# A change to a kernel

A Trainium2 kernel in raw Bass. Each change is traced through the code before it is run; then its result is given, and at the end why.

## The inputs

From the reference program:

~~~python
kernel_name = 'mk_gps_d4_gnn_r8_b511d7'
~~~

The reference program's inputs, by name, type and shape:

~~~text
x: float32 [512, 768]
src: int32 [8704]
dst: int32 [8704]
edge_attr_256: float32 [8704, 256]
edge_type_3: int32 [8704]
edge_type_4: int32 [8704]
L0_gnn_Wn: float32 [768, 768]
L0_gnn_bn: float32 [768]
L0_gnn_We: float32 [768, 256]
L0_gnn_be: float32 [768]
L0_gnn_W1: float32 [3, 768, 1536]
L0_gnn_b1: float32 [3, 768]
L0_gnn_ln_g: float32 [3, 768]
L0_gnn_ln_b: float32 [3, 768]
L0_gnn_W2: float32 [3, 768, 768]
L0_gnn_b2: float32 [3, 768]
L0_gnn_Wqkv: float32 [2304, 768]
L0_gnn_bqkv: float32 [2304]
L0_gnn_Wo: float32 [768, 768]
L0_gnn_bo: float32 [768]
L0_mix_qkv_w: float32 [2304, 768]
L0_mix_qkv_b: float32 [2304]
L0_mix_proj_w: float32 [768, 768]
L0_mix_proj_b: float32 [768]
L0_mix_rf: float32 [256, 96]
L0_ffn_Ws: float32 [768, 8]
L0_ffn_bs: float32 [8]
L0_ffn_W1: float32 [8, 768, 384]
L0_ffn_b1: float32 [8, 384]
L0_ffn_W2: float32 [8, 384, 768]
L0_ffn_b2: float32 [8, 768]
L1_gnn_W1: float32 [3, 768, 768]
L1_gnn_q1: float32 [768, 4]
L1_gnn_k1: float32 [768, 4]
L1_gnn_b1: float32 [768]
L1_gnn_W2: float32 [3, 768, 768]
L1_gnn_q2: float32 [768, 1]
L1_gnn_k2: float32 [768, 1]
L1_gnn_b2: float32 [768]
L1_mix_W_qkv: float32 [768, 2304]
L1_mix_W_proj: float32 [768, 768]
L1_mix_b_proj: float32 [768]
L1_mix_gamma: float32 [768]
L1_mix_beta: float32 [768]
L1_mix_random_features: float32 [256, 64]
L1_ffn_in_weight: float32 [384, 768]
L1_ffn_in_bias: float32 [384]
L1_ffn_out_weight: float32 [384, 768]
L2_gnn_W1: float32 [4, 768, 768]
L2_gnn_root1: float32 [768, 768]
L2_gnn_b1: float32 [768]
L2_gnn_W2: float32 [4, 768, 768]
L2_gnn_root2: float32 [768, 768]
L2_gnn_b2: float32 [768]
L2_gnn_W3: float32 [4, 768, 768]
L2_gnn_root3: float32 [768, 768]
L2_gnn_b3: float32 [768]
L2_mix_w_qkv: float32 [768, 2304]
L2_mix_w_proj: float32 [768, 768]
L2_mix_b_proj: float32 [768]
L2_ffn_Wg: float32 [768, 8]
L2_ffn_W1: float32 [8, 768, 384]
L2_ffn_b1: float32 [8, 384]
L2_ffn_W2: float32 [8, 384, 768]
L2_ffn_b2: float32 [8, 768]
L3_gnn_W_fc: float32 [64, 64]
L3_gnn_attn_l: float32 [12, 64]
L3_gnn_attn_r: float32 [12, 64]
L3_gnn_W_res: float32 [64, 64]
L3_mix_w_qkv: float32 [768, 2304]
L3_mix_w_proj: float32 [768, 768]
L3_mix_b_proj: float32 [768]
L3_ffn_gate_weight: float32 [16, 768]
L3_ffn_Wg: float32 [16, 3072, 768]
L3_ffn_Wu: float32 [16, 3072, 768]
L3_ffn_Wd: float32 [16, 768, 3072]
L3_ffn_Ws_g: float32 [1536, 768]
L3_ffn_Ws_u: float32 [1536, 768]
L3_ffn_Ws_d: float32 [768, 1536]
~~~

## The kernel

This version passes the check below. Parts that the changes do not touch are left out, as marked.

~~~python
import numpy as np
import concourse.bass as bass
from concourse import mybir
from contextlib import ExitStack, contextmanager
STOP = 8
N, D, P = 512, 768, 128
E, EC = 8704, 8704 // 128
KC, NT = D // P, N // P
H8, D8 = 8, 96
M_RF = 256
SLOT, RING = 1024, 6
NB = 4
ME, MF = 8, 384
NE, CAP, FX = 16, 64, 3072
NPAIR = NE // 2
FB, FC = FX // 512, FX // P
XSLOT, XRING = KC * 512, 6
SHARED = 1536
# ... lines 19 to 36 left out
    at, out = 0, {}
# ... lines 38 to 44 left out
        self.sem, self.known, self.found = sem, dict(known), known
        self.n, self.loop, self.final = 0, None, bool(known)
    def tick(self, label=None):
        self.n += 1
        if label is not None:
            self.found[label] = (self.n, self.loop[0] if self.loop else None)
        return 1
    def now(self, ahead=0):
        if not self.loop:
            return self.n + ahead
        name, it = self.loop
        return it * self.known.get(("step", name), 1) + (self.n + ahead)
    def at(self, label, back=0):
        n, name = self.known[label] if self.final else (1, None)
        if name is None:
            return n
        step, times = self.known[("step", name)], self.known[("times", name)]
        if Tally.around and Tally.around[0] == name:
            return Tally.around[1] * step + (n - back * step)
        return n + (times - 1) * step
def program(nc, io, tables):
# ... lines 66 to 68 left out
    with ctx:
        def sb(name, shape, dt=f32):
            return ctx.enter_context(nc.sbuf_tensor(name, list(shape), dt))
# ... lines 72 to 74 left out
        CNT, A_, B_, C_, D_, XN_, T_, QK_, PQ_, XT_, WR_, E_, F_, END = (
            0, 32, 44, 56, 68, 80, 92, 108, 116, 124, 136, 160, 172, 184)
        mem = sb("mem", [P, END * KB])
        def area(kb, a, b, c=None, rows=P):
            size = a * b * (c or 1)
            v = mem[0:rows, int(kb * KB):int(kb * KB) + size]
            if c is None:
                return v.rearrange("p (a b) -> p a b", a=a)
            return v.rearrange("p (a b c) -> p a b c", a=a, b=b)
# ... lines 84 to 90 left out
        XT, XN = chunks(XT_), chunks(XN_)
# ... lines 92 to 105 left out
        probs, probs_t = area(T_, NT, N), area(T_ + 8, NT, N)
        att96, h96 = heads96(C_), heads96(D_)
        pq0, pk0, kv0 = area(PQ_, 2, N), area(PQ_ + 4, NT, M_RF), area(E_, 2, 2 * D8)
        pq1, pk1, kv1 = area(PQ_, 2, 2, N), area(E_, NT, M_RF), area(F_, 2, 2, 2 * P)
        ktok = area(E_, NT, P)
        scores = area(T_, 3, NT, N)
        weights_t = [area(84, NT, N), area(CNT + 24, NT, N)]
        weights_t3 = area(D_, 3, NT, N)
        krow = area(PQ_, 3, N, rows=12)
        mask = [area(E_ + 8 * r, NT, N) for r in range(3)]
        hidden = chunks(A_, 24)
        scale_row = chunks(T_, ME)
        comb_t = area(PQ_, 1, N, rows=ME)[:, 0, :]
        shared_hidden = chunks(T_, SHARED // P)
        weights_g = [area(CNT + 8, NT, N), area(CNT + 16, NT, N)]
# ... lines 121 to 132 stand in the diff
        ident, ones = sb("ident", [P, P]), sb("ones", [P, P])
# ... lines 134 to 139 stand in the diff
        one_row, shift_row = sb("one_row", [1, P], bf16), sb("shift_row", [1, N], bf16)
        down8 = sb("down8", [P, ME])
        stat = sb("stat", [P, 256])
        logit, comb, gate_exp = sb("logit", [P, NT, ME]), sb("comb", [P, NT, ME]), sb("gate_exp", [P, NT, ME])
        kv_diag = sb("kv_diag", [P, 2, P])
        slot_iota = sb("slot_iota", [P, CAP])
        slot_of, score_of = sb("slot_of", [P, NT, NE]), sb("score_of", [P, NT, NE])
        slot_score = sb("slot_score", [P, NPAIR * NE])
        bank = [ctx.enter_context(nc.psum_tensor(f"bank{i}", [P, 512], f32)) for i in range(8)]
        tally = {n: Tally(sem(n), tables.setdefault(n, {})) for n in
                 ("bank_full", "bank_free", "tile_free", "x_tile_free", "agg_done", "act_done", "dve_done", "pool_done")}
        bank_full, bank_free, tile_free, x_tile_free, agg_done, act_done, dve_done, pool_done = (tally[n] for n in tally)
        w_in = [sem(f"w_in{i}") for i in range(RING)]
        x_tile_in = [sem(f"x_tile_in{i}") for i in range(XRING)]
        x_in, cols_in, small_in, edge_in = sem("x_in"), sem("cols_in"), sem("small_in"), sem("edge_in")
        feat_in = [sem(f"feat_in{i}") for i in range(4)]
        onehot_ready, onehot_used = sem("onehot_ready"), sem("onehot_used")
        spilled = [sem(f"spilled{r}") for r in range(REL4 + 1)]
        reloaded, out_done = [sem("reloaded4"), sem("reloaded1")], sem("out_done")
        def col(name, i, rows=P):
            at = cols_at[name] + i
            if isinstance(i, int):
                return cols[0:rows, at:at + 1]
            return cols[0:rows, bass.ds(at, 1)]
# ... lines 164 to 181 left out
        def _(sp):
            sp.dma_start(XT, io["xT"]).then_inc(x_in, 16)
# ... lines 184 to 186 left out
            with sp.Fori(0, io["weights"].shape[0] // RING - 1) as i:
                for s in range(RING):
                    sp.wait_ge(tile_free.sem, i * RING + (s + 1))
# ... lines 190 to 198 left out
            sp.dma_start(io["out"], XT).then_inc(out_done, 16)
            sp.wait_ge(out_done, 16)
        @block.gpsimd
        def _(pool):
            for n in range(4):
                pool.dma_start(edge_i[:, n, :], io["edges"][n]).then_inc(edge_in, 16)
            for name, shape in SMALL:
                pool.dma_start(small[name][tuple(slice(None) for _ in shape)], io[name]).then_inc(small_in, 16)
# ... lines 207 to 219 left out
            nc.gpsimd.memset(ones[:, :], 1.0).then_inc(pool_done.sem, pool_done.tick("zeros"))
            pool.wait_ge(pool_done.sem, pool_done.at("zeros"))
            nc.gpsimd.affine_select(out=ident[:, :], in_=ident[:, :], compare_op=ALU.not_equal, fill=1.0,
                                                   base=0, pattern=[[-1, P]], channel_multiplier=1).then_inc(pool_done.sem, pool_done.tick("ident"))
            pool.wait_ge(pool_done.sem, pool_done.at("ident"))
# ... lines 225 to 268 left out
        def _(pe):
            state = {"tile": 0, "x_tile": 0, "pending": None}
            def mm(out, lhsT, rhs, start=True, stop=True, last=False, transpose=False):
                if transpose:
                    ins = nc.tensor.transpose(out, lhsT, ident[0:lhsT.shape[0], 0:lhsT.shape[0]])
                else:
                    ins = nc.tensor.matmul(out, lhsT, rhs, start=start, stop=stop)
                if state["pending"] and not last:
                    ins.then_inc(state["pending"].sem, state["pending"].tick())
                    state["pending"] = None
                return ins
            def open_bank():
                if bank_full.loop or bank_full.n >= NB:
                    pe.wait_ge(bank_free.sem, bank_full.now(1 - NB))
                return bank[bank_full.n % NB]
            def group(out, pairs, last=True):
                pairs = list(pairs)
                for n, (lhsT, rhs) in enumerate(pairs):
                    end = n == len(pairs) - 1
                    ins = mm(out, lhsT, rhs, n == 0, end, last and end)
                return ins
            def take_tile():
                t = state["tile"]
                value = 16 * (t // RING + 1)
                if tile_free.loop:
                    name, it = tile_free.loop
                    value = it * (16 * (tile_free.known.get(("step", name), RING) // RING)) + value
                pe.wait_ge(w_in[t % RING], value)
                state["tile"] += 1
                return t % RING
# ... lines 299 to 303 left out
            def linear(label, n_out, tiles, moving, ready=None, width=P, extra=None):
                total = sum(n for n, _ in tiles) + (extra is not None)
                for m in range(n_out):
                    out = open_bank()[0:width, :]
                    k = 0
                    for n, rows in tiles:
                        slot = take_tile()
                        for j in range(n):
                            if m == 0 and ready:
                                ready(k)
                            k += 1
                            ins = mm(out, ring[0:rows, slot, j * width:(j + 1) * width], moving(k - 1),
                                     k == 1, k == total, k == total)
                        if k < total - (extra is not None):
                            state["pending"] = tile_free
                    if extra is not None:
                        ins = mm(out, ring[0:ME, slot, KC * P:KC * P + P], extra, False, True, True)
                    state["pending"] = tile_free
                    ins.then_inc(bank_full.sem, bank_full.tick((label, m)))
            def to_tokens(label, source, ready=None):
                blocks = [(t, m) for t in range(NT) for m in range(KC)]
                for n in range(KC):
                    out = open_bank()
                    for j, (t, m) in enumerate(blocks[4 * n:4 * n + 4]):
                        if ready and t == 0:
                            ready(m)
                        ins = mm(out[:, j * P:(j + 1) * P], source[:, m, t * P:(t + 1) * P], None, last=j == 3, transpose=True)
                    ins.then_inc(bank_full.sem, bank_full.tick((label, n)))
# ... lines 332 to 341 left out
            def after(what, label, back=0):
                return lambda k: pe.wait_ge(what.sem, what.at((label, k), back))
# ... lines 344 to 351 left out
            of = lambda source: (lambda k: source[:, k, :])
            WHOLE, BY96 = [(KC, P)], [(H8, D8)]
# ... lines 354 to 387 left out
                        pe.wait_ge(act_done.sem, act_done.at(("group", n - 2)))
# ... lines 389 to 396 left out
            pe.wait_ge(act_done.sem, act_done.at(("group", len(GROUPS) * len(PACKED) - 2)))
# ... lines 398 to 408 left out
            def softmax_attention():
# ... lines 410 to 412 left out
                for h in range(H8):
# ... lines 414 to 426 left out
                    for c in range(NT):
                        out = open_bank()
                        for t in range(NT):
                            ins = mm(out[:, t * P:(t + 1) * P], probs[:, t, c * P:(c + 1) * P], None,
                                     last=t == NT - 1, transpose=True)
# ... lines 432 to 504 left out
                    ins.then_inc(bank_full.sem, bank_full.tick((tag, "scale", e)))
# ... lines 506 to 570 left out
            def weights_transposed(tag, h, r, buf):
                pe.wait_ge(dve_done.sem, dve_done.at((tag, "diag", h)))
                for c in range(NT):
                    out = open_bank()
                    for t in range(NT):
                        ins = mm(out[:, t * P:(t + 1) * P], scores[:, buf, t, c * P:(c + 1) * P], diag[h % 2][:, t, :],
                                 last=t == NT - 1)
                    ins.then_inc(bank_full.sem, bank_full.tick((tag, "weights_t", h, r, c)))
            def rgat(which, source, tiles, ready, q, k):
                tag, heads, relations = which
                rows = [tokens(a) for a in (A_, B_, C_)]
# ... lines 582 to 641 left out
            def rgcn_layer(tag, ready):
                x_rows = tokens(T_)
# ... lines 644 to 656 left out
            if STOP >= 1:
                linear("nodes0", KC, WHOLE, x_n, after(dve_done, "ln0"))
                linear("edge_part", KC, [(2, P)], of(edge_sum_t), lambda k: pe.wait_ge(bank_free.sem, bank_free.at(("edge_sum_t", k))))
# ... lines 660 to 662 left out
                with loop(pe, "gnn0", 3, (bank_full, tile_free, agg_done)):
                    to_tokens("tok0", chunks(A_), lambda m: pe.wait_ge(dve_done.sem, dve_done.at(("nodes", m), 1)))
# ... lines 665 to 675 left out
            if STOP >= 3:
# ... lines 677 to 679 left out
                rgat(RGAT2, of(h96), BY96, lambda k: pe.wait_ge(dve_done.sem, dve_done.at((("rgat1", "elu"), k))), small["q2"], small["k2"])
# ... lines 681 to 694 left out
            def graph_attention():
                ft_t, ft_rows = chunks(B_), tokens(A_)
                for m in range(KC):
                    pe.wait_ge(dve_done.sem, dve_done.at(("ln6", m)))
                    out = open_bank()
                    mm(out[:, :], small["fc"][:, :], XN[:, m, :], last=True).then_inc(bank_full.sem, bank_full.tick(("ft", m)))
                to_tokens("ft_rows", ft_t, after(bank_free, "ft"))
                for m in range(KC):
                    out = open_bank()
                    mm(out[:, :], small["res"][:, :], XN[:, m, :], last=True).then_inc(bank_full.sem, bank_full.tick(("res", m)))
# ... lines 705 to 707 left out
                def aggregated(h):
                    out = open_bank()
                    m = h // 2
                    for c in range(NT):
                        pe.wait_ge(bank_free.sem, bank_free.at((tag, "weights_t", h, 0, c)))
                        ins = mm(out[:, :], ft_rows[:, c, m * P:(m + 1) * P], weights_g[h % 2][:, c, :],
# ... lines 714 to 721 left out
                    if h:
                        aggregated(h - 1)
                aggregated(heads - 1)
            def experts():
                out = open_bank()
                all_of(dve_done, "ln7")
                ins = group(out[0:NE, :], [(small["L3_gate"][:, k, :], XN[:, k, :]) for k in range(KC)])
                ins.then_inc(bank_full.sem, bank_full.tick("x_logit"))
                linear("shared_up", 2 * SHARED // P, WHOLE, x_n)
                linear("shared_down", KC, WHOLE * 2, of(shared_hidden), after(dve_done, "shared_hidden"))
                state["pending"] = None
                while state["tile"] % RING:
                    take_tile()
                to_tokens("x_rows", XN)
                for label, n in (("slots", 2), ("score", 1)):
                    out = open_bank()
                    pe.wait_ge(dve_done.sem, dve_done.at("x_slots"))
                    for t in range(NT):
# ... lines 740 to 752 stand in the diff
                                [(place[:, t, p * P:(p + 1) * P], score_of[:, t, :]) for t in range(NT)], p == NPAIR - 1)
                ins.then_inc(bank_full.sem, bank_full.tick("x_slot_score"))
                for p in range(NPAIR):
                    out = open_bank()
                    for t in range(NT):
                        ins = mm(out[:, t * P:(t + 1) * P], place[:, t, p * P:(p + 1) * P], None, last=t == NT - 1, transpose=True)
                    ins.then_inc(bank_full.sem, bank_full.tick(("x_place_t", p)))
                while bank_full.n % NB:
                    out = open_bank()
                    mm(out[:, 0:P], ones[:, :], ident[:, :], last=True).then_inc(bank_full.sem, bank_full.tick())
# ... lines 763 to 769 stand in the diff
                            out = open_bank()
                            slots = [take_x_tile(pair, tiles) for e in range(2)]
                            for k in range(KC):
                                for e, rows in enumerate(half_rows):
                                    ins = mm(out[rows, :], x_pair[:, k, rows], x_ring[:, slots[e], k * 512:(k + 1) * 512],
                                             k == 0, k == KC - 1, k == KC - 1)
                                    if k == KC - 1 and e == 0:
                                        ins.then_inc(x_tile_free.sem, x_tile_free.tick())
                            state["pending"] = x_tile_free
                            ins.then_inc(bank_full.sem, bank_full.tick((kind, b)))
                    for b in range(FB):
                        out = open_bank()
                        pe.wait_ge(dve_done.sem, dve_done.at(("x_h", b)))
                        for c in range(4):
                            ins = nc.tensor.transpose(out[:, c * P:(c + 1) * P], x_hidden[:, b, c * P:(c + 1) * P], ident[:, :])
                            if state["pending"]:
                                ins.then_inc(state["pending"].sem, state["pending"].tick())
                                state["pending"] = None
                        ins.then_inc(bank_full.sem, bank_full.tick(("x_h_t", b)))
                    for half in range(2):
                        out = open_bank()
                        for j in range(3):
                            slots = [take_x_tile(pair, tiles) for e in range(2)]
                            for k in range(8):
                                c = 8 * j + k
                                pe.wait_ge(bank_free.sem, bank_free.at(("x_h_t", c // 4)))
                                for e, rows in enumerate(half_rows):
                                    ins = mm(out[rows, 0:D // 2], x_hidden_t[:, c, rows],
                                             x_ring[:, slots[e], k * (D // 2):(k + 1) * (D // 2)], c == 0, c == FC - 1, k == 7)
                                    if k == 7 and e == 0:
# ... lines 800 to 811 stand in the diff
                linear("xq", KC, WHOLE, x_n)
                linear("xk", KC, WHOLE, x_n)
                linear("xv", KC, WHOLE, x_n)
                linear("proj3", KC, WHOLE, of(chunks(T_)), after(dve_done, "xy"))
            if STOP >= 8:
                norm_sums("ln7", XT, after(dve_done, "proj3_x"))
                experts()
        @block.scalar
        def _(act):
            ev_reader = [None, None]
            def filled():
                return bank[bank_free.n % NB]
            def linear(label, n_out, dst, func=ACT.Identity, bias=None, width=P, scale=1.0, before=None):
                for m in range(n_out):
                    act.wait_ge(bank_full.sem, bank_free.now(1))
                    src = filled()
                    if before:
                        before(m)
                    how = {} if bias is None else {"bias": bias(m)}
                    nc.scalar.activation(dst(m), src[0:width, :], func, scale=scale, **how).then_inc(bank_free.sem, bank_free.tick((label, m)))
            def residual(label, bias=None):
                for m in range(KC):
                    act.wait_ge(bank_full.sem, bank_free.now(1))
                    src = filled()
                    if ev_reader[m % 2]:
                        act.wait_ge(dve_done.sem, dve_done.at(ev_reader[m % 2]))
                    how = {} if bias is None else {"bias": bias(m)}
                    nc.scalar.activation(EV[:, m % 2, :], src[:, :], ACT.Identity, **how).then_inc(bank_free.sem, bank_free.tick((label, m)))
                    ev_reader[m % 2] = (label + "_x", m)
# ... lines 841 to 844 left out
            def to_tokens(label, dst):
                flat = dst.rearrange("p t f -> p (t f)")
                for n in range(KC):
                    act.wait_ge(bank_full.sem, bank_free.now(1))
                    nc.scalar.activation(flat[:, n * 4 * P:(n + 1) * 4 * P], filled()[:, :], ACT.Identity).then_inc(
                        bank_free.sem, bank_free.tick((label, n)))
            def norm(label, values):
# ... lines 852 to 855 left out
                nc.scalar.activation(rstd[:, :], bank[6][:, :], ACT.Sqrt, scale=1.0 / D, bias=eps_col[:, :]).then_inc(
                    act_done.sem, act_done.tick((label, "std")))
            def of(dst):
                return lambda m: dst[:, m, :]
# ... lines 860 to 868 left out
            for t in range(NT):
                nc.scalar.activation(edge_sum[:, t, :], bank[4 + t][:, 0:256], ACT.Identity).then_inc(act_done.sem, act_done.tick("edge_sum"))
# ... lines 871 to 873 left out
            def unweighted(p):
                high = (fresh[1], fresh[3], cnt[1])[p]
                nc.scalar.activation(high, high, ACT.Identity, scale=1.0 / PACK).then_inc(act_done.sem, act_done.tick(("unweighted", p)))
            for p in range(len(PACKED)):
                for g, (_, stop) in enumerate(GROUPS):
# ... lines 879 to 886 left out
                    for c in range(NT):
                        nc.scalar.activation(high[:, c, :], banks[c][:, :], ACT.Identity, scale=1.0 / PACK, bias=round_col[:, :]).then_inc(
                            act_done.sem, act_done.tick(("rounded", n)))
                        nc.scalar.activation(group_sum[:, c, :], banks[c][:, :], ACT.Identity, bias=shift_col[:, :]).then_inc(
                            act_done.sem, act_done.tick(("group", n)))
                    act.wait_ge(act_done.sem, act_done.at(("rounded", n)))
                    nc.scalar.activation(high, high, ACT.Identity, scale=float(PACK), bias=unround_col[:, :]).then_inc(
# ... lines 894 to 902 left out
            def softmax_attention():
# ... lines 904 to 910 left out
                for h in range(H8):
                    for t in range(NT):
                        act.wait_ge(bank_full.sem, bank_free.now(1))
                        src = filled()
# ... lines 915 to 924 left out
            def performer96():
# ... lines 926 to 938 left out
                for h in range(H8):
# ... lines 940 to 952 left out
                    src = filled()
# ... lines 954 to 967 left out
                    nc.scalar.activation(scale_row[:, e, :], filled()[:, :], ACT.Identity).then_inc(bank_free.sem, bank_free.tick((tag, "scale", e)))
                linear((tag, "up1"), ME * MF // P - KC, lambda m: hidden[:, KC + m, :], func, lambda m: col(bias, KC + m))
                residual(tag)
            def performer64():
# ... lines 972 to 981 left out
                for p in range(KC):
# ... lines 983 to 994 left out
                    for s in range(2):
                        half = slice(64 * s, 64 * s + 64)
# ... lines 997 to 1007 left out
            def edge_scores(tag, heads, h, r, buf):
                act.wait_ge(bank_full.sem, bank_free.now(1))
                src = filled()
# ... lines 1011 to 1017 left out
            def rgat(which, xr):
# ... lines 1019 to 1032 left out
                for h in range(heads):
                    for r in range(relations):
                        n = relations * h + r
                        for c in range(NT):
                            dst = weights_t[n % 2] if tag == "rgat1" else weights_t3[:, r]
                            act.wait_ge(bank_full.sem, bank_free.now(1))
                            src = filled()
# ... lines 1040 to 1057 left out
                if tag == "rgat2":
                    for m in range(KC):
                        act.wait_ge(bank_full.sem, bank_free.now(1))
                        src = filled()
                        ev_free(m % 2, ("rgat2_x", m))
                        nc.scalar.activation(EV[:, m % 2, :], src[:, :], ACT.Identity, bias=col("L1_gnn_b2", m)).then_inc(bank_free.sem, bank_free.tick((tag, "out", m)))
            def elu_attention():
# ... lines 1065 to 1073 left out
                for p in range(KC):
# ... lines 1075 to 1079 left out
                    src = filled()
                    for s in range(2):
                        half = slice(64 * s, 64 * s + 64)
# ... lines 1083 to 1090 left out
                    src = filled()
# ... lines 1092 to 1103 left out
            if STOP >= 1:
# ... lines 1105 to 1108 left out
                with loop(act, "gnn0", 3, (bank_free, act_done)) as layer:
# ... lines 1110 to 1113 left out
                    for m in range(KC):
                        act.wait_ge(dve_done.sem, dve_done.at(("lnh", m)))
                        nc.scalar.activation(chunks(B_)[:, m, :], chunks(B_)[:, m, :], ACT.Relu, bias=col("L0_gnn_ln_b", layer * KC + m), scale=col("L0_gnn_ln_g", layer * KC + m)).then_inc(act_done.sem, act_done.tick(("relu0", m)))
# ... lines 1117 to 1140 left out
            def graph_attention():
# ... lines 1142 to 1153 left out
                def aggregated(h):
                    half = slice(64 * (h % 2), 64 * (h % 2) + 64)
                    act.wait_ge(bank_full.sem, bank_free.now(1))
                    nc.scalar.activation(chunks(D_)[half, h // 2, :], filled()[half, :], ACT.Identity).then_inc(
# ... lines 1158 to 1173 left out
            def feature_mix():
                for j, (name, dst) in enumerate((("xq", A_), ("xk", B_))):
                    for m in range(KC):
                        act.wait_ge(bank_full.sem, bank_free.now(1))
                        nc.scalar.activation(chunks(dst)[:, m, :], filled()[:, :], ACT.Identity, accum_out=stat[:, 6 * j + m:6 * j + m + 1]).then_inc(bank_free.sem, bank_free.tick((name, m)))
# ... lines 1179 to 1182 left out
                residual("proj3", bias_of("L3_mix_b_proj"))
            def experts():
                act.wait_ge(dve_done.sem, dve_done.at(("xy", KC - 1)))
                for s in range(XRING):
                    act.dma_start(x_ring[:, s, :], io["experts"][s]).then_inc(x_tile_in[s], 16)
                act.wait_ge(bank_full.sem, bank_free.now(1))
                src = filled()
                nc.scalar.activation(choose[:, 1, :], src[0:NE, :], ACT.Sigmoid)
                nc.scalar.activation(choose[:, 0, :], src[0:NE, :], ACT.Identity).then_inc(bank_free.sem, bank_free.tick("x_logit"))
                for m in range(SHARED // P):
                    act.wait_ge(bank_full.sem, bank_free.now(1))
                    nc.scalar.activation(shared_hidden[:, m, :], filled()[:, :], ACT.Silu).then_inc(bank_free.sem, bank_free.tick(("shared_gate", m)))
                    act.wait_ge(bank_full.sem, bank_free.now(1))
                    src = filled()
                    ev_free(m % 2, ("shared_hidden", m))
                    nc.scalar.activation(EV[:, m % 2, :], src[:, :], ACT.Identity).then_inc(bank_free.sem, bank_free.tick(("shared_up", m)))
                residual("shared")
                to_tokens("x_rows", x_rows)
# ... lines 1201 to 1210 stand in the diff
                    act.wait_ge(bank_full.sem, bank_free.now(1))
                    nc.scalar.activation(place_t[:, p, :], filled()[:, :], ACT.Identity).then_inc(bank_free.sem, bank_free.tick(("x_place_t", p)))
                while bank_free.n % NB:
                    own = slice((bank_free.n % NB) * P, (bank_free.n % NB + 1) * P)
                    act.wait_ge(bank_full.sem, bank_free.now(1))
                    nc.scalar.activation(mean[:, own], filled()[:, 0:P], ACT.Identity).then_inc(bank_free.sem, bank_free.tick())
                for n in range(2):
# ... lines 1218 to 1223 stand in the diff
                            bank_free.sem, bank_free.tick(("x_gate", b)))
                        act.wait_ge(bank_full.sem, bank_free.now(1))
                        src = filled()
                        if b >= 2:
                            act.wait_ge(dve_done.sem, dve_done.at(("x_h", b - 2)))
                        nc.scalar.activation(EV[:, b % 2, :], src[:, :], ACT.Identity).then_inc(
                            bank_free.sem, bank_free.tick(("x_up", b)))
                    for b in range(FB):
                        act.wait_ge(bank_full.sem, bank_free.now(1))
                        nc.scalar.activation(x_hidden_t[:, 4 * b:4 * b + 4, :], filled()[:, :].rearrange("p (c s) -> p c s", c=4),
                                             ACT.Identity).then_inc(bank_free.sem, bank_free.tick(("x_h_t", b)))
                    for half in range(2):
                        act.wait_ge(bank_full.sem, bank_free.now(1))
                        src = filled()
# ... lines 1238 to 1247 stand in the diff
                feature_mix()
            if STOP >= 8:
                norm("ln7", XN)
                experts()
        @block.vector
        def _(dve):
            v = nc.vector
            def add_up(label, x, m):
                if 1 <= m < KC - 1:
                    dve.wait_ge(dve_done.sem, dve_done.now())
                    v.tensor_tensor(mean[:, :], x[:, 0, :] if m == 1 else mean[:, :], x[:, m, :], ALU.add).then_inc(
                        dve_done.sem, dve_done.tick((label, "part")))
            def norm(label, src, dst):
                dve.wait_ge(agg_done.sem, agg_done.at((label, "sum")))
                for k in range(KC):
                    v.scalar_tensor_tensor(dst[:, k, :], bank[7][:, :], -1.0 / D, src[:, k, :], ALU.mult, ALU.add).then_inc(
                        dve_done.sem, dve_done.tick((label, "d", k)))
                dve.wait_ge(act_done.sem, act_done.at((label, "std")))
                v.reciprocal(rstd[:, :], rstd[:, :]).then_inc(dve_done.sem, dve_done.tick())
                dve.wait_ge(dve_done.sem, dve_done.now())
                for k in range(KC):
                    v.tensor_tensor(dst[:, k, :], dst[:, k, :], rstd[:, :], ALU.mult).then_inc(dve_done.sem, dve_done.tick((label, k)))
            def residual(label, full=None, before=None):
                for m in range(KC):
                    dve.wait_ge(bank_free.sem, bank_free.at((full or label, m)))
                    v.tensor_tensor(XT[:, m, :], XT[:, m, :], EV[:, m % 2, :], ALU.add).then_inc(dve_done.sem, dve_done.tick((label + "_x", m)))
                    if before:
                        add_up(before, XT, m)
# ... lines 1276 to 1283 left out
            v.tensor_copy(slot_iota[:, :], iota_i[:, 0:CAP]).then_inc(dve_done.sem, dve_done.tick())
            v.tensor_copy(edge_f[:, 0:2, :], edge_i[:, 0:2, :]).then_inc(dve_done.sem, dve_done.tick())
            for p, (first, second) in enumerate(PACKED):
# ... lines 1287 to 1291 left out
                v.tensor_tensor(edge_f[:, 2 + p, :], edge_f[:, 2 + p, :], edge_f[:, 5, :], ALU.add).then_inc(
# ... lines 1293 to 1315 left out
            for r in range(REL4):
# ... lines 1317 to 1319 left out
                else:
                    v.tensor_tensor(EV[:, 1, :], EV[:, 1, :], degree[r], ALU.add).then_inc(dve_done.sem, dve_done.tick())
# ... lines 1322 to 1330 left out
            for c in range(NT):
                own = slice(c * P, (c + 1) * P)
                v.tensor_tensor(EV[:, 0, own], ident[:, :], EV[:, 1, own], ALU.mult).then_inc(dve_done.sem, dve_done.tick())
# ... lines 1334 to 1394 left out
                    dve.wait_ge(bank_free.sem, bank_free.at((tag, "scale", e)))
# ... lines 1396 to 1537 left out
            if STOP >= 5:
                norm("ln4", XT, XN)
                elu_attention()
                with loop(dve, "rgcn", 2, (dve_done,)):
                    dve.wait_ge(bank_free.sem, bank_free.at((("rgcn", "out"), KC - 1)))
                    for m in range(KC):
                        v.tensor_copy(XN[:, m, :], chunks(T_)[:, m, :]).then_inc(dve_done.sem, dve_done.tick((("rgcn", "x"), m)))
# ... lines 1545 to 1547 left out
            def graph_attention():
# ... lines 1549 to 1552 left out
                def joined(m):
                    x = chunks(D_)[:, m, :]
                    dve.wait_ge(bank_free.sem, bank_free.at((tag, "agg", 2 * m + 1)))
                    v.tensor_tensor(x, x, chunks(C_)[:, m, :], ALU.add).then_inc(dve_done.sem, dve_done.tick())
                    dve.wait_ge(dve_done.sem, dve_done.now())
                    v.scalar_tensor_tensor(XT[:, m, :], x, 0.0, XT[:, m, :], ALU.max, ALU.add).then_inc(
# ... lines 1559 to 1567 left out
            def feature_mix():
                q, k, val, kk, y = chunks(A_), chunks(B_), chunks(C_), chunks(D_), chunks(T_)
                dve.wait_ge(dve_done.sem, dve_done.now())
                for j, (name, x, dst) in enumerate((("xq", q, y), ("xk", k, kk))):
                    for m in range(KC):
                        dve.wait_ge(bank_free.sem, bank_free.at((name, m)))
                        at = 12 + 6 * j + m
                        v.tensor_tensor_reduce(out=dst[:, m, :], in0=x[:, m, :], in1=x[:, m, :], scale=1.0, scalar=0.0,
                                                    op0=ALU.mult, op1=ALU.add, accum_out=stat[:, at:at + 1]).then_inc(dve_done.sem, dve_done.tick("x_squares"))
# ... lines 1577 to 1588 left out
                v.tensor_scalar(sums, sums, float(N), None, ALU.add).then_inc(dve_done.sem, dve_done.tick())
# ... lines 1590 to 1600 left out
            def experts():
# ... lines 1602 to 1606 left out
                for n in range(CAP // 8):
                    v.max(stat[0:NE, 0:8], logits).then_inc(dve_done.sem, dve_done.tick())
                    dve.wait_ge(dve_done.sem, dve_done.now())
                    v.match_replace(logits, stat[0:NE, 0:8], logits, -BIG).then_inc(dve_done.sem, dve_done.tick())
                    dve.wait_ge(dve_done.sem, dve_done.now())
                v.tensor_scalar(taken, logits, -BIG, None, ALU.is_equal).then_inc(dve_done.sem, dve_done.tick())
                dve.wait_ge(dve_done.sem, dve_done.now())
                v.tensor_tensor_scan(logits, ranks, taken, 0.0, ALU.mult, ALU.add).then_inc(dve_done.sem, dve_done.tick())
                dve.wait_ge(dve_done.sem, dve_done.now())
                v.tensor_tensor(taken, taken, logits, ALU.mult).then_inc(dve_done.sem, dve_done.tick())
                dve.wait_ge(dve_done.sem, dve_done.now())
                v.tensor_scalar(taken, taken, -1.0, None, ALU.add).then_inc(dve_done.sem, dve_done.tick("x_slots"))
                for m in range(SHARED // P):
                    dve.wait_ge(bank_free.sem, bank_free.at(("shared_up", m)))
                    v.tensor_tensor(shared_hidden[:, m, :], shared_hidden[:, m, :], EV[:, m % 2, :], ALU.mult).then_inc(dve_done.sem, dve_done.tick(("shared_hidden", m)))
                residual("shared")
                dve.wait_ge(bank_free.sem, bank_free.at(("x_slots", 0)))
                for t in range(NT):
# ... lines 1625 to 1639 stand in the diff
                feature_mix()
            if STOP >= 8:
                norm("ln7", XT, XN)
                experts()
            dve.wait_ge(dve_done.sem, dve_done.now())
            v.tensor_copy(stat[:, 0:1], stat[:, 0:1]).then_inc(dve_done.sem, dve_done.tick("result"))
# ... lines 1646 to 1650 left out
def weight_tiles(w, width_out=P, rows=P, rest=None):
    k, n = w.shape
    blocks = k // rows
    per = H8 if rows == D8 else min(KC, blocks)
# ... lines 1655 to 1781 left out
    return {"experts": expert_tiles(a)} if STOP >= 8 else {}
~~~

## The check

Each version is built for the chip and then run in the instruction-level simulator with its race detector on. The run must end, and the outputs must be finite and agree with the reference within bounds. A version can fail by a data race, a semaphore race, a deadlock, NaN or inf, wrong values, a read of memory that it has not written, or a refusal by the build. The simulator fills memory that was never written with NaN and refuses most reads of bytes that still belong to an earlier tile. The race detector takes semaphore waits and drains, with what follows from them, as order. Queue order serves between TensorE's matmuls and transposes, except in the row-tile case below; on another engine it does not order a compute instruction's write after an earlier compute instruction's read, whatever the distance. It also counts as data races, when nothing orders them, two engines on one PSUM bank and 32-partition quadrant, reads included; two matmuls from different row tiles of one tiling mode into one bank and quadrant; and two Pool instructions in which different Q7 cores both read or both write the same 16 partitions, the cores being counted from each operand's start partition. A wait on an engine's compute instruction covers its earlier compute instructions. Most reads of SBUF or PSUM bytes last written under another tensor's name are refused, padding included.

## Change 1, to the kernel above

~~~diff
--- before.py
+++ after.py
@@ -121,12 +121,11 @@
         x_ring = area(0, XRING, XSLOT)
         place_t = area(72, NPAIR, N)
         x_rows = tokens(T_)
-        x_hidden, x_hidden_t = area(T_, FB, 512), area(T_ + 12, FC, P)
+        x_hidden, x_hidden_t = area(WR_, FB, 512), area(WR_ + 12, FC, P)
         choose = area(PQ_, 4, N, rows=NE)
         x_pair = area(PQ_, KC, P)
-        x_slots = area(WR_, KC, NE * CAP)
         place = area(E_, NT, NE * CAP)
-        x_out = area(E_, NPAIR, D)
+        x_out = area(F_ + 4, 1, D)[:, 0, :]
         cols_at, n_cols = column_starts()
         cols = sb("cols", [P, n_cols])
         small = {name: sb(name, shape) for name, shape in SMALL}
@@ -134,6 +133,7 @@
         neg_half, neg_half_pair = sb("neg_half", [P, M_RF]), sb("neg_half_pair", [P, 2, M_RF])
         EV = sb("EV", [P, 2, N])
         mean, rstd = sb("mean", [P, N]), sb("rstd", [P, N])
+        x_back = [mean[:, :], rstd[:, :]]
         diag = [buf[:, :].rearrange("p (t d) -> p t d", t=NT) for buf in (mean, rstd)]
         degree = [EV[:, 0, :], mean[:, :], rstd[:, :], area(F_, 1, N)[:, 0, :]]
         eps_col, shift_col, round_col, unround_col = (sb(n, [P, 1]) for n in ("eps_col", "shift_col", "round_col", "unround_col"))
@@ -740,13 +740,7 @@
                         ins = mm(out[:, t * NE:(t + 1) * NE], choose[:, n, t * P:(t + 1) * P], None, last=t == NT - 1, transpose=True)
                     ins.then_inc(bank_full.sem, bank_full.tick(("x_" + label, 0)))
                 all_of(bank_free, "x_rows")
-                for m in range(KC):
-                    for half in range(2):
-                        out = open_bank()
-                        pe.wait_ge(dve_done.sem, dve_done.at("x_place"))
-                        some = slice(half * 512, half * 512 + 512)
-                        ins = group(out[:, :], [(x_rows[:, t, m * P:(m + 1) * P], place[:, t, some]) for t in range(NT)])
-                        ins.then_inc(bank_full.sem, bank_full.tick(("x_gather", m, half)))
+                pe.wait_ge(dve_done.sem, dve_done.at("x_place"))
                 out = open_bank()
                 for p in range(NPAIR):
                     ins = group(out[:, p * NE:(p + 1) * NE],
@@ -763,7 +757,13 @@
                 pe.wait_ge(bank_free.sem, bank_free.at(("x_place_t", NPAIR - 1)))
                 tiles = 2 * (2 * FB + FB)
                 with loop(pe, "pairs", NPAIR, (bank_full, x_tile_free)) as pair:
-                    pe.wait_ge(dve_done.sem, dve_done.at("x_pair"))
+                    for j in range(2):
+                        out = open_bank()
+                        for m in range(3 * j, 3 * j + 3):
+                            ins = group(out[:, m % 3 * P:(m % 3 + 1) * P],
+                                        [(x_rows[:, t, m * P:(m + 1) * P], place[:, t, bass.ds(pair * P, P)]) for t in range(NT)], m % 3 == 2)
+                        ins.then_inc(bank_full.sem, bank_full.tick(("x_gather", j)))
+                    pe.wait_ge(bank_free.sem, bank_free.at(("x_gather", 1)))
                     half_rows = [slice(CAP * e, CAP * e + CAP) for e in range(2)]
                     for b in range(FB):
                         for kind in ("x_gate", "x_up"):
@@ -800,12 +800,14 @@
                                         ins.then_inc(x_tile_free.sem, x_tile_free.tick())
                             state["pending"] = x_tile_free
                         ins.then_inc(bank_full.sem, bank_full.tick(("x_down", half)))
-                    mm(bank[7][:, 0:1], ones[:, :], ident[:, 0:1])
-                for m in range(KC):
-                    out = open_bank()
                     pe.wait_ge(bank_free.sem, bank_free.at(("x_down", 1)))
-                    ins = group(out[:, :], [(x_out[:, p, m * P:(m + 1) * P], place_t[:, p, :]) for p in range(NPAIR)])
-                    ins.then_inc(bank_full.sem, bank_full.tick(("experts", m)))
+                    for m in range(KC):
+                        out = open_bank()
+                        if state["pending"]:
+                            mm(bank[7][:, 0:1], ones[:, :], ident[:, 0:1])
+                        ins = mm(out[:, :], x_out[:, m * P:(m + 1) * P],
+                                 place_t[:, bass.ds(pair, 1), :].rearrange("p a n -> p (a n)"), last=True)
+                        ins.then_inc(bank_full.sem, bank_full.tick(("experts", m)))
             if STOP >= 7:
                 norm_sums("ln6", XT, after(dve_done, "moe2_x"))
                 graph_attention()
@@ -1201,10 +1203,6 @@
                 for label, dst in (("slots", slot_of), ("score", score_of)):
                     act.wait_ge(bank_full.sem, bank_free.now(1))
                     nc.scalar.activation(dst[:, :, :], filled()[:, 0:NT * NE].rearrange("p (t e) -> p t e", t=NT), ACT.Identity).then_inc(bank_free.sem, bank_free.tick(("x_" + label, 0)))
-                for m in range(KC):
-                    for half in range(2):
-                        act.wait_ge(bank_full.sem, bank_free.now(1))
-                        nc.scalar.activation(x_slots[:, m, half * 512:half * 512 + 512], filled()[:, :], ACT.Identity).then_inc(bank_free.sem, bank_free.tick(("x_gather", m, half)))
                 act.wait_ge(bank_full.sem, bank_free.now(1))
                 nc.scalar.activation(slot_score[:, :], filled()[:, 0:NPAIR * NE], ACT.Identity).then_inc(bank_free.sem, bank_free.tick("x_slot_score"))
                 for p in range(NPAIR):
@@ -1218,6 +1216,10 @@
                     ev_free(n, None)
                 act.wait_ge(bank_free.sem, bank_free.at("x_slot_score"))
                 with loop(act, "pairs", NPAIR, (bank_free, act_done)) as pair:
+                    for j in range(2):
+                        act.wait_ge(bank_full.sem, bank_free.now(1))
+                        nc.scalar.activation(x_pair[:, 3 * j:3 * j + 3, :], filled()[:, 0:3 * P].rearrange("p (c s) -> p c s", c=3),
+                                             ACT.Identity).then_inc(bank_free.sem, bank_free.tick(("x_gather", j)))
                     for b in range(FB):
                         act.wait_ge(bank_full.sem, bank_free.now(1))
                         nc.scalar.activation(x_hidden[:, b, :], filled()[:, :], ACT.Silu).then_inc(
@@ -1238,10 +1240,13 @@
                         for e in range(2):
                             rows = slice(CAP * e, CAP * e + CAP)
                             ins = nc.scalar.activation(
-                                x_out[rows, bass.ds(pair, 1), half * (D // 2):(half + 1) * (D // 2)].rearrange("p a f -> p (a f)"),
+                                x_out[rows, half * (D // 2):(half + 1) * (D // 2)],
                                 src[rows, 0:D // 2], ACT.Identity, scale=slot_score[rows, bass.ds(pair * (NE + 2) + e, 1)])
                         ins.then_inc(bank_free.sem, bank_free.tick(("x_down", half)))
-                residual("experts")
+                    for m in range(KC):
+                        act.wait_ge(bank_full.sem, bank_free.now(1))
+                        act.wait_ge(dve_done.sem, dve_done.at(("experts_x", m - 2) if m >= 2 else ("experts_x", m + KC - 2), m < 2))
+                        nc.scalar.activation(x_back[m % 2], filled()[:, :], ACT.Identity).then_inc(bank_free.sem, bank_free.tick(("experts", m)))
             if STOP >= 7:
                 norm("ln6", XN)
                 graph_attention()
@@ -1625,15 +1630,16 @@
                     slots = place[:, t, :].rearrange("p (e s) -> p e s", e=NE)
                     v.tensor_tensor(slots, slot_iota[:, :].rearrange("p (a s) -> p a s", a=1).to_broadcast([P, NE, CAP]),
                                          slot_of[:, t, :].rearrange("p (e a) -> p e a", a=1).to_broadcast([P, NE, CAP]), ALU.is_equal).then_inc(dve_done.sem, dve_done.tick("x_place"))
-                dve.wait_ge(bank_free.sem, bank_free.at(("x_gather", KC - 1, 1)))
                 with loop(dve, "pairs", NPAIR, (dve_done,)) as pair:
-                    dve.wait_ge(bank_full.sem, bank_full.at(("x_up", FB - 1), 1))
-                    v.tensor_copy(x_pair, x_slots[:, :, bass.ds(pair * P, P)]).then_inc(dve_done.sem, dve_done.tick("x_pair"))
                     for b in range(FB):
                         dve.wait_ge(bank_free.sem, bank_free.at(("x_up", b)))
                         v.tensor_tensor(x_hidden[:, b, :], x_hidden[:, b, :], EV[:, b % 2, :], ALU.mult).then_inc(
                             dve_done.sem, dve_done.tick(("x_h", b)))
-                residual("experts")
+                    dve.wait_ge(dve_done.sem, dve_done.now())
+                    for m in range(KC):
+                        dve.wait_ge(bank_free.sem, bank_free.at(("experts", m)))
+                        v.tensor_tensor(XT[:, m, :], XT[:, m, :], x_back[m % 2], ALU.add).then_inc(
+                            dve_done.sem, dve_done.tick(("experts_x", m)))
             if STOP >= 7:
                 norm("ln6", XT, XN)
                 graph_attention()
~~~

### Trace

1. Hunks in order.
 - Layout: `x_hidden`, `x_hidden_t` move from `T_` to `WR_`; `x_slots` is dropped; `x_out` shrinks to one pair at `F_ + 4`.
 - `x_back` is added as a view of `mean` and `rstd`.
 - PE prologue: twelve `x_gather` groups go, with their `open_bank` calls; the wait on `x_place` stays, hoisted.
 - PE loop head: two gather groups per pair, using `place` with a dynamic index, then a wait on `bank_free`.
 - PE loop tail: six `experts` groups per pair; the dummy matmul to bank 7 moves inside.
 - ACT prologue: twelve evacuations into `x_slots` go.
 - ACT loop head: two evacuations into `x_pair`.
 - ACT loop tail: `x_out` loses its pair index; six evacuations into `x_back` with waits on `dve_done`.
 - DVE: the wait on the last gather and the `x_pair` copy go; six adds into `XT` per pair.

2. Layout. `chunks(XT_)` holds 6*512 values in the 12 KB from 124 to 136, so a value is 4 bytes. `x_ring` is 0..72, `place_t` 72..88, `x_rows` 92..104, `x_pair` 116..119, `XT` 124..136, `x_hidden` 136..148, `x_hidden_t` 148..160, `place` 160..176, `x_out` 176..179. Everything live in the loop is disjoint; leaving `T_` is needed, since `x_rows` is now read on every pair.

3. Does a weight DMA still reach 136..160 when ACT writes `x_hidden`? `while state["tile"] % RING: take_tile()` makes PE wait for the padding tiles before the `x_rows` transposes, and ACT waits on `bank_full` of later groups. PE's reads of the ring for `shared_down` are earlier in that same order. Closed by those waits.

4. Bank rotation. An iteration now has 2 gather + 12 gate/up + 6 `x_h_t` + 2 down + 6 experts = 28 groups, against 20 before. Both are multiples of `NB` = 4, and the `while ... % NB` padding aligns the entry. ACT makes 2+12+6+2+6 = 28 ticks as well. The twelve removed groups were also a multiple of 4.

5. Pending tick. After the last down tile `pending` is `x_tile_free`. At experts m=0 the dummy matmul has `last=False`, so it ticks and clears `pending`; m=1..5 skip it. At the next loop head `pending` is None, as at entry. Tiles per pair are 12*2 + 2*3*2 = 36 = `tiles`. Closed by `if state["pending"]`. The refill lines are left out, so their queue cannot be read here.

6. Gather. Three groups of four matmuls fill columns 0:128, 128:256 and 256:384 of one bank. Each starts with `start=True`; the PSUM page of the Trainium skill says this clears the bits and not the data. Each sum is complete before the next starts, so no partial sum is lost. ACT copies `0:3 * P` into `x_pair[:, 3j:3j+3, :]`, shapes [128, 3, 128]. ACT's rewrite on the next pair comes after waits on groups that PE issued after reading `x_pair`. Shapes and order close.

7. `x_back`. DVE ticks per iteration are 6 + 6 = 12. With n0 at entry, `("experts_x", 4)` is n0+11 and `("experts_x", 5)` is n0+12. On pair 0, m=0 waits for n0-1 and m=1 for n0, both reached before the loop. On pair 3, m=0 waits for 36+n0-1, the add m=4 of pair 2. m=2 waits for `experts_x` 0 of the same pair. On pair 7, m=0 waits for 84+n0-1. No deadlock arises: DVE's adds need only `bank_free` of `("experts", m)`, and ACT trails by two. The old readers of `mean` and `rstd` lie behind `dve_done` waits such as the one for `x_h`.

8. DVE adds. `dve.wait_ge(dve_done.sem, dve_done.now())` covers the prior pair's `XT` writes, and `bank_free` of `("experts", m)` covers `x_back[m % 2]`. The sum over eight pairs equals the old PSUM sum over `p`, apart from rounding. `EV` at b=0,1 of the next pair is safe: ACT has waited for `x_h_t` groups, which PE issued after waiting for `x_h`.

9. `x_out`. ACT rewrites rows 0:64 and 64:128 on the next pair after `bank_full` waits beyond the six experts matmuls. PE reads after `bank_free.at(("x_down", 1))`. `place_t[:, bass.ds(pair, 1), :]` is [128, 512] with its first read after `x_place_t` is awaited. Closed.

10. Removed block and its waits. After the twelve gathers stood the group that reads `place` and `score_of`: `[(place[:, t, p * P:(p + 1) * P], score_of[:, t, :]) for t in range(NT)]`. Who orders the write of `score_of` before it? ACT writes it with the `for label, dst in (("slots", slot_of), ("score", score_of))` evacuation and ticks `("x_score", 0)`.
 Let R be the count of the last `x_rows` group. Then slots is R+1, score is R+2, and `x_slot_score` is opened at `bank_full.n` = R+2.

11. Waits of PE in front of that read, in the new version:
 - `all_of(bank_free, "x_rows")` names `x_rows`, count R at most.
 - `open_bank` waits for `bank_full.now(1 - NB)` = R+2-3 = R-1.
 - `pe.wait_ge(dve_done.sem, dve_done.at("x_place"))` goes through DVE, whose latest wait on ACT before `x_place` is `bank_free.at(("x_slots", 0))`, count R+1. The `is_equal` operations read `slot_iota` and `slot_of` only and wait for no score.
 The highest count implied is therefore R+1. The write of `score_of` is tied to R+2.

12. Was it covered before? With twelve gathers between, `x_slot_score` opened at n = R+14 and its `open_bank` waited for R+11, which includes R+2. The first gathers already reach it: the one opened at R+5 waits for R+2. These `open_bank` waits were the only order. Now nothing carries it.

13. Could queue order or an engine rule cover it? ACT is the writer and PE the reader. The Trainium skill's architecture page says that engines run in parallel and synchronise only through semaphores. PE's own wait at R+1 covers ACT instructions up to the slots copy, not the following one. In time the score copy probably finishes during DVE's four `is_equal` operations of 1024 elements, so the values may well be right, but nothing makes that an order.

14. The remaining consumer, `slot_score`, is written by ACT at R+3 and ACT waits for `("x_slot_score")` before its loop. `place` is ordered by the hoisted wait. The `x_place_t` groups read only `place` and `ident`. These close.

15. Weighing. Capacity, bank counts, tile ticks, loop-carried waits and the accumulation in `XT` all hold. The one fault is PE's read of `score_of` in the `x_slot_score` group, unordered against ACT's write of it, on every schedule. It comes before the pair loop, so it should be met first. The forecast is a data race reported on `score_of`; stale or unwritten data is less likely, because of the DVE time in between.

Verdict before the run: it fails with a data race (chance of passing: 5 in 100).

### Result

The version failed with a data race.

~~~text
RaceCondition: Single-core race (core 0)
READ(score_of) without proper synchronization with prior op WRITE(score_of) which is Activation instruction #1430, but this READ is only synchronized with Activation instructions through #1429.
Prior Instruction I-11722 : ACT Activation wait:S[bank_full]>=975 out=[dt.float32@score_of_set:[[64, 128], [1, 64]]] in=[dt.float32@bank2_set:[[512, 128], [1, 64]], 0, 1, 0] func=ActivationFunctionType.Identity  update:S[bank_free]++1
Current Instruction I-8211 :  PE Matmult wait:S[bank_free]>=972 out=[dt.float32@bank3_set:[[512, 128], [1, 16]]] in=[dt.float32@score_of_set:[[64, 128], [1, 16]], dt.float32@mem_set+40960:[[47104, 128], [1, 128]]] start_tensor_calc=True stop_tensor_calc=False tile_size=(128, 128) tile_position=(0, 0) 
~~~

## Trying a fix

Steps 10 to 13 found this fault. The ACT write of `score_of`, #1430, waits for `bank_full` 975, which is R+2; the PE read's `bank_free` wait of 972 is R-1, and `x_place` raises cover only to #1429, the slots copy. A direct wait for `("x_score", 0)` is missing.

~~~diff
--- before.py
+++ after.py
@@ -742,4 +742,5 @@
                 all_of(bank_free, "x_rows")
                 pe.wait_ge(dve_done.sem, dve_done.at("x_place"))
+                pe.wait_ge(bank_free.sem, bank_free.at(("x_score", 0)))
                 out = open_bank()
                 for p in range(NPAIR):
~~~

The new wait reaches the tick of the `score_of` copy, R+2 = 975, before the group reads it. ACT needs only a bank that PE has already filled, so no cycle forms, and no tick or bank count changes. The remaining risk is a second fault in the pair loop that this race hid, such as the reuse of `mean` and `rstd` or a dynamic slice; the printed waits appear to cover those. Chance of passing: 86 in 100.

The patched version passed the check.

The pass confirms that the added wait cures the race and that the loop of pairs, never reached before, brings no second fault under the check; the refill lines stay unread, and the patched version was not run on a chip. The wait adds only the producer order that the read needs and gives up no part of the change. A wait on `("x_score", 0)` by DVE before its last `x_place` tick would serve too, but holds DVE for data it does not read.

## Why change 1 failed

The deciding rule is in the Trainium skill's architecture page: engines run in parallel and order only through semaphores, and unsynchronised access to the same memory is a real hazard. Before the change the `open_bank` waits from the fourth `x_gather` group on, and the later count in the `open_bank` of `x_slot_score` itself, protected the read, although they were there to free banks. A chip therefore has no guarantee against stale scores; whether the delay on DVE hides it is not run.

The trace in hindsight. Steps 10 to 12 decided it, and their conclusion stands. The wording of step 13 slips: its "PE's own wait at R+1" is the count reached through DVE. PE's own waits on `bank_free` reach R at most, by `all_of(bank_free, "x_rows")`, whose body is left out; the `open_bank` of the group waits for R-1, the 972 of the message.

The failing run confirms the missing order, not step 13's estimate of the timing, and it does not settle the loop in steps 4 to 9, since the race lies ahead of it. The patched version leaves every line of that loop as the change wrote it, and it passed. That bears out the 28 groups, the 36 tiles and the waits for `x_back` under the check. It also bears out what steps 3 and 5 took from ring and refill lines that are partly left out, though those lines remain unread.

To carry over. When groups are removed from a rotating bank sequence, list every later access, on the matmul queue or on an engine ordered through it, that relied on their `open_bank` waits. Recompute the highest evacuation count still implied, including counts reached through another engine, against the count of each operand's writer.
